# Rescheduling of the routing, row scatter, expert prefetch and residual reload around the early attention units

A Trainium2 kernel in raw Bass, reviewed for correctness before it was run.

## The reference

~~~python
import numpy as np
import jax
import jax.numpy as jnp
def _softmax(x, axis=-1):
    return jax.nn.softmax(x, axis=axis)
def _gelu(x):
    return jax.nn.gelu(x, approximate=True)
def _silu(x):
    return jax.nn.silu(x)
def _sigmoid(x):
    return jax.nn.sigmoid(x)
def _layernorm(x, axis=-1, eps=1e-05):
    m = jnp.mean(x, axis=axis, keepdims=True)
    v = jnp.var(x, axis=axis, keepdims=True)
    return (x - m) / jnp.sqrt(v + eps)
def _scatter_add(tgt, idx, src, axis=0):
    return tgt.at[idx].add(src)
def _segment_sum(src, seg, n):
    return jax.ops.segment_sum(src, seg, n)
kernel_name = 'mk_prb_d1_jaxref_r8_dca872'
def setup_inputs(seed: int=0):
    np.random.seed(seed)
    _w = jnp.asarray
    def _L0_attn_setup():
        import jax, jax.numpy as jnp
        import numpy as np
        EMB = 128
        HEADS = 16
        HEAD_SIZE = EMB // HEADS
        B, T = (2, 256)
        key = jax.random.key(seed)
        k1, k2, k3 = jax.random.split(key, 3)
        x = jax.random.normal(k1, (B, T, EMB), dtype=jnp.float32)
        w_qkv = jax.random.normal(k2, (EMB, 3 * EMB), dtype=jnp.float32) * EMB ** (-0.5)
        w_proj = jax.random.normal(k3, (EMB, EMB), dtype=jnp.float32) * EMB ** (-0.5)
        b_proj = jnp.zeros((EMB,), dtype=jnp.float32)
        return {'x': x, 'w_qkv': w_qkv, 'w_proj': w_proj, 'b_proj': b_proj}
    _L0_attn_in = _L0_attn_setup()
    def _L0_ffn_setup():
        import jax, jax.numpy as jnp
        import numpy as np
        HIDDEN = 128
        INTER = 512
        N_EXPERTS = 8
        TOP_K = 2
        INIT_STD = 0.02
        key = jax.random.key(seed)
        ks = jax.random.split(key, 6)
        x = jax.random.normal(ks[0], (2, 128, HIDDEN), dtype=jnp.float32)
        Wg = jax.random.normal(ks[1], (N_EXPERTS, HIDDEN), dtype=jnp.float32) * INIT_STD
        W1 = jax.random.normal(ks[2], (N_EXPERTS, HIDDEN, INTER), dtype=jnp.float32) * INIT_STD
        b1 = jnp.zeros((N_EXPERTS, INTER), dtype=jnp.float32)
        W2 = jax.random.normal(ks[3], (N_EXPERTS, INTER, HIDDEN), dtype=jnp.float32) * INIT_STD
        b2 = jnp.zeros((N_EXPERTS, HIDDEN), dtype=jnp.float32)
        return {'x': x, 'Wg': Wg, 'W1': W1, 'b1': b1, 'W2': W2, 'b2': b2}
    _L0_ffn_in = _L0_ffn_setup()
    _d = {'L0_attn_x': _L0_attn_in['x'], 'L0_attn_w_qkv': _L0_attn_in['w_qkv'], 'L0_attn_w_proj': _L0_attn_in['w_proj'], 'L0_attn_b_proj': _L0_attn_in['b_proj'], 'L0_ffn_Wg': _L0_ffn_in['Wg'], 'L0_ffn_W1': _L0_ffn_in['W1'], 'L0_ffn_b1': _L0_ffn_in['b1'], 'L0_ffn_W2': _L0_ffn_in['W2'], 'L0_ffn_b2': _L0_ffn_in['b2']}
    _x0 = _d['L0_attn_x']
    _d['L0_attn_x'] = jax.random.normal(jax.random.fold_in(jax.random.key(seed), 1), (4, 1024, 128), dtype=_x0.dtype)
    del _x0
    return _d
def reference(L0_attn_x, L0_attn_w_qkv, L0_attn_w_proj, L0_attn_b_proj, L0_ffn_Wg, L0_ffn_W1, L0_ffn_b1, L0_ffn_W2, L0_ffn_b2):
    def _L0_attn_ref(x, w_qkv, w_proj, b_proj):
        import jax, jax.numpy as jnp
        import numpy as np
        EMB = 128
        HEADS = 16
        HEAD_SIZE = EMB // HEADS
        B, T = (2, 256)
        Bb, Tt, C = x.shape
        qkv = x @ w_qkv
        q, k, v = jnp.split(qkv, 3, axis=-1)
        q = q.reshape(Bb, Tt, HEADS, HEAD_SIZE).transpose(0, 2, 1, 3)
        k = k.reshape(Bb, Tt, HEADS, HEAD_SIZE).transpose(0, 2, 1, 3)
        v = v.reshape(Bb, Tt, HEADS, HEAD_SIZE).transpose(0, 2, 1, 3)
        scale = HEAD_SIZE ** (-0.5)
        wei = jnp.einsum('bhqd,bhkd->bhqk', q, k) * scale
        causal = jnp.tril(jnp.ones((Tt, Tt), dtype=bool))
        wei = jnp.where(causal, wei, -jnp.inf)
        wei = jax.nn.softmax(wei, axis=-1)
        out = jnp.einsum('bhqk,bhkd->bhqd', wei, v)
        out = out.transpose(0, 2, 1, 3).reshape(Bb, Tt, C)
        out = out @ w_proj + b_proj
        return out
    def _L0_ffn_ref(x, Wg, W1, b1, W2, b2):
        import jax, jax.numpy as jnp
        import numpy as np
        HIDDEN = 128
        INTER = 512
        N_EXPERTS = 8
        TOP_K = 2
        INIT_STD = 0.02
        orig_shape = x.shape
        xt = x.reshape(-1, HIDDEN)
        T = xt.shape[0]
        logits = xt @ Wg.T
        topk_logits, topk_idx = jax.lax.top_k(logits, TOP_K)
        w = jax.nn.softmax(topk_logits, axis=-1)
        rows = jnp.arange(T)[:, None]
        gates = jnp.zeros((T, N_EXPERTS), xt.dtype).at[rows, topk_idx].add(w)
        h = jnp.einsum('th,ehi->tei', xt, W1) + b1
        h = jax.nn.gelu(h, approximate=False)
        o = jnp.einsum('tei,eih->teh', h, W2) + b2
        y = jnp.einsum('te,teh->th', gates, o)
        return y.reshape(orig_shape)
    x = L0_attn_x
    xn = _layernorm(x, axis=-1)
    x = x + _L0_attn_ref(xn, L0_attn_w_qkv, L0_attn_w_proj, L0_attn_b_proj) + _L0_ffn_ref(xn, L0_ffn_Wg, L0_ffn_W1, L0_ffn_b1, L0_ffn_W2, L0_ffn_b2)
    return x
_drawn_inputs = setup_inputs
def setup_inputs(seed=0):
    import zlib
    import numpy as np
    out = dict(_drawn_inputs(seed))
    spreads = {'L0_attn_b_proj': (0.0, 0.1), 'L0_ffn_b1': (0.0, 0.483), 'L0_ffn_b2': (0.0, 0.1)}
    factors = {}
    for name, (base, spread) in spreads.items():
        noise = np.random.default_rng([zlib.crc32(name.encode()), seed]).standard_normal(out[name].shape)
        drawn = base * np.exp(spread * noise) if base else spread * noise
        out[name] = jnp.asarray(drawn.astype(out[name].dtype))
    for name, factor in factors.items():
        out[name] = (out[name] * factor).astype(out[name].dtype)
    return out
~~~

## The kernel before

This version passed the check below.

Parts that the change does not touch are left out, as marked.

~~~python
from contextlib import ExitStack
import concourse.bass as bass
import numpy as np
from concourse import mybir
F32 = mybir.dt.float32
F32R = mybir.dt.float32r
BF16 = mybir.dt.bfloat16
I32 = mybir.dt.int32
ACT = mybir.ActivationFunctionType
ALU = mybir.AluOpType
AX = mybir.AxisListType
B, T, C = 4, 1024, 128
TOK = B * T
P = 128
NT = TOK // P
TPB = T // P
H, D = 16, 8
HG = 4
G4 = H // HG
UNITS = B * G4
E, I = 8, 512
CH = I // P
W = 512
EPS = 1e-5
SCALE = float(D) ** -0.5
LOW = -3.0e38
MASKED = -1.0e30
BK = 256
TOPK = 2
NBLK = (TOPK * TOK - E) // BK + E
GB = 4
FILL = 384
SLOTS = NBLK * BK
XW = C + 1
SPARE = 6
BACK = TOPK * TOK + SPARE * P
THR = TOK // BK
VD = D + 1
VPAD = 32
K_ID, K_MASK, K_U, K_ONE = 0, P, P + W, 2 * P + W
K_RANK = 3 * P + W
K_THR = K_RANK + E
K_LOWER = K_THR + THR
K_BLK = K_LOWER + E * E
K_DEST = K_BLK + NBLK
CONSTS = K_DEST + TOPK * NT + SPARE
SUB = [(0, j, P * j, W - P * j) for j in range(4)] + [(1, j, W, W) for j in range(4)] + \
      [(1, j, P * j, T - P * j) for j in range(4, TPB)]
NS = len(SUB)
DIAG = [s for s, (c, j, q, n) in enumerate(SUB) if q == P * j]
MAXES = [[(0, 0, P, 0), (2, 0, 3 * P, 0)], [(3, 0, W, 0)], [(1, 0, 2 * P, 0), (5, W, 2 * P, 0)]] + \
        [[(i, 0, W, 1)] for i in range(4, TPB)] + [[(4, W, P, 0), (6, W, 3 * P, 0)], [(7, W, W, 0)]]
NM = HG * len(MAXES)
HALF_M = HG * 3
EARLY_M = 18
FFN_UNIT = list(range(4, UNITS - 1))
GROUP_OF = {u: f for f, u in enumerate(FFN_UNIT)}
NGRP = len(FFN_UNIT)
FIRST = [NBLK * f // NGRP for f in range(NGRP + 1)]
VG_TILES = [[TPB * b + t for t in x] for b in range(B) for x in ((0, 1, 2), (3, 4, 5), (6, 7))]
NORM_TILES = [range(0, 4), range(4, 8)] + [range(TPB * b, TPB * b + TPB) for b in range(1, B)]
PIECES = 13
BESIDE_M = 3
ROUTE = 12
# ... lines 65 to 73 left out
def sent(lane, f):
    return len(range(lane, BK // P * FIRST[f], SPARE))
def half_of(f, i):
    return [b for b in blocks_of(f) if (b - FIRST[f]) // 2 == i]
def maxima():
    return [("max", n, m) for n in range(UNITS) for m in range(NM)]
def with_negations(group):
    return list(group) + [("negate", x[1], int(x[2] == NM - 1)) for x in group if x[2] in (HALF_M - 1, NM - 1)]
def setup_parts():
    parts = [("stats", 0), ("stats", 1), ("weights",), ("norm", 0), ("norm", 1), ("warm", -1, -3, 20)]
    parts += [("xt", 0), ("warm", -1, -2, 5), ("xt", 1), ("warm", -1, -1, 6)]
    parts += [("qk", 0, j, c) for c in range(2) for j in range(2)]
    parts += [("relay", 0)] + [("fetch", e) for e in range(E)] + [("relay", 1)]
    parts += [("vg", 0), ("stats", 2), ("norm", 2), ("vg", 1), ("vg", 2), ("stats", 3), ("norm", 3)]
    parts.append(("warm", -1, 0, 20))
    for i in range(0, EARLY_M, 2):
        parts += [("warm", -1, i + 1, 3)] + with_negations(maxima()[i:i + 2])
        if i + 2 == HALF_M:
            parts.append(("rows", 0, 0))
    return parts
BESIDE = {
    (0, 0): [("relay", 2), ("w1", 0), ("clear", 0), ("clear", 1)],
    (0, 1): [("xt", 2), ("w1", 1), ("clear", 2)],
    (0, 2): [("xt", 3), ("w1", 2), ("w1_out", 0), ("clear", 3)],
    (0, 3): [("vg", 3), ("w1", 3), ("w1_out", 1), ("clear", 4)],
    (0, 4): [("vg", 4), ("stats", 4), ("norm", 4), ("w1_out", 2), ("clear", 5)],
    (0, 5): [("vg", 5), ("xt", 4), ("w1_out", 3), ("clear", 6)],
    (0, 6): [("xt", 5), ("vg", 6), ("clear", 7)],
    (0, 7): [("vg", 7), ("w1", 4), ("clear", 8)],
    (0, 8): [("vg", 8), ("xt", 6), ("w1", 5), ("clear", 9)],
    (0, 9): [("xt", 7), ("vg", 9), ("w1", 6), ("w1_out", 4), ("clear", 10)],
    (0, 10): [("vg", 10), ("w1", 7), ("w1_out", 5), ("clear", 11)],
    (0, 11): [("vg", 11), ("w1_out", 6), ("clear", 12)],
    (1, 0): [("route", 0), ("w1_out", 7)],
    (1, 1): [("route", 1), ("route", 2)],
    (1, 2): [("route", 3)],
    (1, 3): [("route", 4), ("gate",), ("prefix",)],
    (1, 4): [("route", 5)],
    (1, 5): [("route", 6)],
    (1, 6): [("route", 7)],
    (1, 7): [("route", 8)],
    (1, 8): [("route", 9), ("route", 10)],
    (1, 9): [("route", 11)],
}
def row_phase(n, s, maxima):
    low, high = [x for x in maxima if x[2] % HG < 2], [x for x in maxima if x[2] % HG >= 2]
    first = [(low, 1), (high, 0)] if len(low) >= len(high) else [(high, 0), (low, 1)]
    parts = []
    for beside, half in first:
        parts += beside[:1] + [("scores", n, s, half)] + beside[1:]
    return parts
def counts(n):
    if n in GROUP_OF:
        rest = NM - BESIDE_M * len(blocks_of(GROUP_OF[n]))
        return [rest * (i + 1) // NS - rest * i // NS for i in range(NS)]
    first = {0: [6, 6, 6], 2: [6, 6, 6]}.get(n, [4, 4, 4])
    rest = {0: 24, 1: 18, UNITS - 1: 0}.get(n, 24)
    return first + [rest * (i + 1) // 9 - rest * i // 9 for i in range(9)]
def unit_parts(n, stream):
    parts, f, nf = [], GROUP_OF.get(n), GROUP_OF.get(n + 1)
    late_rows = []
    def take(count):
        group = with_negations([next(stream) for _ in range(count)])
        late_rows.extend(("rows",) + x[1:] for x in group if x[0] == "negate")
        return group
    def late_values():
        if n > 0:
            parts.extend([("values", n - 1, NS - 1), ("evacuate", n - 1, 1)])
    if n >= 1 and n + 2 < UNITS:
        parts.append(("relay", n + 2))
    if f is not None:
        for b in blocks_of(f):
            parts.append(("hidden", f, b))
            if b - FIRST[f] == 1:
                late_values()
            parts.extend(take(BESIDE_M))
        if f + 1 < NGRP:
            parts.append(("load_up", f + 1))
    subs = [(b, u) for b in blocks_of(f) for u in range(BK // P)] if f is not None else []
    step_of = (2, 3, 4, 5, 7, 8) if len(subs) == 6 else range(2, 2 + len(subs))
    for s in range(NS):
        due, late_rows[:] = list(late_rows), []
        group = take(counts(n)[s])
        parts.append(("step", n, s))
        only = [x for x in group if x[0] == "max"]
        parts.extend(row_phase(n, s, only[:4]))
        parts.extend(x for x in group if x not in only[:4])
        if s == 0 and f is None:
            late_values()
        if s > 0:
            parts.append(("values", n, s - 1))
        parts.extend(due)
        parts.extend(BESIDE.get((n, s), []))
        if s == 1 and n > 0:
            parts.append(("turn", n - 1, 1))
        if subs and s - 1 in step_of:
            parts.append(("send", f) + subs[step_of.index(s - 1)])
        if subs and s in step_of:
            parts.append(("down", f) + subs[step_of.index(s)])
        if s == 4:
            parts.append(("evacuate", n, 0))
        if s == 3 and n % G4 == 0 and n > 0:
            parts.append(("columns", n // G4 - 1, 1))
        if s == 6:
            parts.append(("turn", n, 0))
        if s in (5, 7) and (n == 6 or (n % G4 == 0 and n > G4)):
            parts.append(("project", 0 if n == 6 else n // G4 - 1, s // 2 - 2))
        if s in (2, 3, 4, 5) and n % G4 == 1 and n // G4 + 1 < B:
            parts.append(("qk", n // G4 + 1, s % 2, s // 2 - 1))
        if s == 8 and n % G4 == G4 - 1:
            parts.append(("columns", n // G4, 0))
        if s == 11 and n == UNITS - 1:
            parts.append(("project", B - 1, 0))
        if s == 9 and f is not None and f + 1 < NGRP:
            parts.append(("load_down", f + 1))
        if nf is not None and s == 8:
            parts.append(("load_rows", nf))
            if nf == 0:
                parts.extend([("reload",), ("load_up", 0), ("load_down", 0)])
        if nf is not None and s in (10, 11):
            parts.append(("rows_in", nf, s - 10))
        step = NS * n + s - (NS + 10)
        if 0 <= step < 22:
            parts.extend([("scatter", 0, 0)] * (TOPK * NT * (step + 1) // 22 - TOPK * NT * step // 22))
        if n == UNITS - 1 and s == 0:
            parts.extend(("fetch_back", b) for b in range(B))
        if n == UNITS - 1 and s in (2, 4, 6, 8):
            b = (2, 4, 6, 8).index(s)
            parts.append(("combine", b))
            if b < B - 1:
                parts.append(("store", b, 0))
    parts.extend(late_rows)
    return parts
def aim(n, s):
    if (n, s) == (0, 0):
        return 0
    return 2900 if n in GROUP_OF else 3300 if n == UNITS - 1 else 4000
def array_use(part):
    what = part[0]
    if what == "scores":
        return SUB[part[2]][3] // 2
    if what == "values":
        return 4 * SUB[part[2]][3]
    if what == "max":
        return W // 4
    return {"turn": 1024, "xt": 1024, "columns": 1024, "rows_in": 1024, "project": 2048, "down": 2048, "rows": 256,
            "qk": 3 * W, "vg": 9 * (C + E), "hidden": 12 * BK}.get(what, 0)
def fill(parts):
    out = []
    for i, x in enumerate(parts):
        if x[0] != "step":
            out.append(x)
            continue
        end = next((j for j in range(i + 1, len(parts)) if parts[j][0] == "step" or parts[j][0] == "hidden"), len(parts))
        n, s = x[1:]
        short = aim(n, s) - sum(array_use(y) for y in parts[i:end])
        if short > 0:
            out.append(("warm", n, s, -(-short // FILL)))
    return out
def schedule():
# ... lines 234 to 236 left out
    n = UNITS - 1
    parts += [("store", B - 1, 0), ("values", n, NS - 1), ("warm", n, NS, 4), ("evacuate", n, 1), ("turn", n, 1),
              ("warm", n, NS + 1, 4), ("columns", B - 1, 1), ("warm", n, NS + 2, 3), ("project", B - 1, 1),
              ("store", B - 1, 1)]
    parts = fill(parts)
    scatters = iter([(t, k) for k in range(TOPK) for t in range(NT)])
    return [("scatter",) + next(scatters) if x[0] == "scatter" else x for x in parts]
SCHED = schedule()
FREES = {"xt": "D", "qk": "D", "vg": "A", "max": "D", "prefix": "D", "rows": "A", "turn": "D", "columns": "A",
         "project": "D", "rows_in": "D", "down": "D"}
AUX = [x for x in SCHED if x[0] in FREES]
AUXI = {x: i for i, x in enumerate(AUX)}
NEXT_AUX = {x: next((y for y in SCHED[i:] if y[0] in FREES), None) for i, x in enumerate(SCHED) if x[0] == "warm"}
D_AFTER = {x: sum(FREES[y[0]] == "D" for y in AUX[:i + 1]) for i, x in enumerate(AUX)}
A_AFTER = {x: sum(FREES[y[0]] == "A" for y in AUX[:i + 1]) for i, x in enumerate(AUX)}
PAIRS = [x for x in SCHED if x[0] in ("scores", "hidden")]
PAIRI = {x: i for i, x in enumerate(PAIRS)}
HIGH = {x: i for i, x in enumerate(x for x in SCHED if x[0] in ("xt", "qk", "rows_in"))}
NORMS = {x: i for i, x in enumerate(x for x in SCHED if x[0] == "norm")}
STATS = {x: i for i, x in enumerate(x for x in SCHED if x[0] == "stats")}
XT = {x: i for i, x in enumerate(x for x in SCHED if x[0] == "xt")}
VALS = {x: i for i, x in enumerate(x for x in SCHED if x[0] == "values")}
EVAC = {x: i for i, x in enumerate(x for x in SCHED if x[0] == "evacuate")}
SELS = {x: i for i, x in enumerate(x for x in SCHED if x[0] == "scores" and x[2] in DIAG)}
TURNS = {x: i for i, x in enumerate(x for x in SCHED if x[0] == "turn")}
PROJ = {x: i for i, x in enumerate(x for x in SCHED if x[0] == "project")}
ROWS = {x: i for i, x in enumerate(x for x in SCHED if x[0] == "rows")}
RELAYS = [x for x in SCHED if x[0] == "relay"]
LAST_MAX = {(n, c): max(D_AFTER["max", n, m] for m in (range(HALF_M) if c == 0 else range(HALF_M, NM)))
            for n in range(UNITS) for c in range(2)}
PACED = {x: [y for y in SCHED[:i] if y[0] == "scores"][-1] for i, x in enumerate(SCHED)
         if x[0] == "scatter" and any(y[0] == "scores" for y in SCHED[:i])}
def both(table, n, s):
    return max(table["scores", n, s, half] for half in range(2)) + 1
# ... lines 271 to 279 left out
def layer_kernel(nc, x, w_qkv, w_proj, b_proj, Wg, W1, b1, W2, b2, consts, out):
    ctx = ExitStack()
    with ctx:
        def sb(name, shape, dt=F32):
            return ctx.enter_context(nc.sbuf_tensor(name, shape, dt))
        def sem(name):
            return ctx.enter_context(nc.semaphore(name))
# ... lines 287 to 291 left out
        blk_no = cst[0:1, K_BLK:K_BLK + NBLK]
        dest = [cst[:, K_DEST + NT * k:K_DEST + NT * k + NT] for k in range(TOPK)]
        spare = cst[:, K_DEST + TOPK * NT:K_DEST + TOPK * NT + SPARE]
        wall = sb("wall", [P, 3 * C + E])
        wh, wl = sb("wh", [P, 3 * C + E], F32R), sb("wl", [P, 3 * C + E], F32R)
        wp, bp = sb("wp", [P, C]), sb("bp", [P, C])
        smallT = sb("smallT", [P, 72])
        b1T, wgT = smallT[:, 0:32], smallT[:, 64:72]
        xrow = sb("xrow", [P, NT, XW])
        xn = xrow[:, :, 0:C]
        xh, xl = sb("xh", [P, TOK], F32R), sb("xl", [P, TOK], F32R)
# ... lines 303 to 306 left out
        zero = cmask[:, 0:C]
        v = sb("v", [P, NT * H * VD + VPAD])
        probs = sb("probs", [P, 2, HG, W])
        maxes, mrow = sb("maxes", [P, TPB, 2, HG]), sb("mrow", [P, 4, HG])
# ... lines 311 to 321 left out
        ysb = sb("ysb", [P, 2 * GB, C])
        r12 = sb("r12", [P, TOPK, NT])
        posi, eb = sb("posi", [P, TOPK, NT], I32), sb("eb", [1, NBLK], I32)
        w1_in = hid[:, :, :, :].rearrange("p a b c -> p (a b c)").rearrange("p (e i) -> p e i", i=I)
        zrow = ysb[:, :, :].rearrange("p a c -> p (a c)")[:, 0:SPARE * XW].rearrange("p (v c) -> p v c", c=XW)
# ... lines 327 to 331 left out
        def gtile(i):
            return tmp[:, i * NT * E:(i + 1) * NT * E].rearrange("p (t e) -> p t e", e=E)
        norms = tmp[:, 6 * NT * E:]
        stats, meanvar = (norms[:, a * NT:(a + k) * NT].rearrange("p (t s) -> p t s", s=k) for a, k in ((0, 6), (6, 2)))
        rstd, veps = norms[:, 8 * NT:9 * NT], norms[:, 9 * NT:10 * NT]
        logits, eq, first1, rest, first2, slotv = (gtile(i) for i in range(6))
        scan = [attnT[:, 416 * i:416 * i + 416].rearrange("p (t e) -> p t e", e=E) for i in range(2)]
        tmp2 = xsin[:, :, :].rearrange("p t c -> p (t c)")
# ... lines 340 to 346 left out
        sc = [ctx.enter_context(nc.psum_tensor(f"sc{i}", [P, 2, W], F32)) for i in range(2)]
        aux = [ctx.enter_context(nc.psum_tensor(f"aux{i}", [P, W], F32)) for i in range(3)]
        ov = ctx.enter_context(nc.psum_tensor("ov", [P, W], F32))
        w1_scr = nc.dram_tensor("w1_scr", [E, P, 2 * I], F32, kind="Internal").ap()
        b_scr = nc.dram_tensor("b_scr", [E, P, CH + C], F32, kind="Internal").ap()
        xs = nc.dram_tensor("xs", [SLOTS, XW], F32, kind="Internal").ap()
        ys = nc.dram_tensor("ys", [BACK, C], F32, kind="Internal").ap()
# ... lines 354 to 363 left out
        cnt_ready, dlt_ready, ex_ready, slots_ready = sem("cnt_ready"), sem("dlt_ready"), sem("ex_ready"), sem("slots_ready")
        scattered, reloaded, based, gathered = sem("scattered"), [sem(f"reloaded{b}") for b in range(B)], sem("based"), [sem(f"gathered{b}") for b in range(B)]
        relayed = [sem(f"relayed{i}") for i in range(3)]
        aux_ready, aux_d, aux_a, high_done = sem("aux_ready"), sem("aux_d"), sem("aux_a"), sem("high_done")
# ... lines 368 to 381 left out
        def _(sp):
# ... lines 383 to 396 left out
            for part in SCHED:
                what = part[0]
                if what == "relay":
                    n = part[1]
                    i, rows = n % 3, slice(32 * (n % G4), 32 * (n % G4) + 32)
                    if n < 3:
                        sp.wait_ge(zeroed, 7)
                    else:
                        sp.wait_ge(sc_ready, both(PAIRI, n - 3, NS - 1))
                    if n % G4 == 0:
                        sp.wait_ge(aux_d, D_AFTER["qk", n // G4, 1, 1])
                    for r in range(3):
                        sp.dma_start(kT[i][r:P:4, :].bitcast(F32), (kqh, kql, kqh)[r][rows, 0, :].bitcast(F32)) \
                            .then_inc(relayed[i], 16)
                        if n == 0:
                            continue
                        sp.dma_start(qT[i][r:P:4, :].bitcast(F32), (kqh, kqh, kql)[r][rows, 1, :].bitcast(F32)) \
                            .then_inc(relayed[i], 16)
                    if n >= 3:
                        sp.dma_start(qT[i][3:P:4, :].bitcast(F32), mid(zero[0:32, :], T // P)).then_inc(relayed[i], 16)
                elif what == "fetch":
                    e = part[1]
                    sp.dma_start(w1_in[:, e, :], W1[e]).then_inc(w1_loaded, 16)
                elif what == "clear":
                    i = part[1]
                    sp.wait_ge(zrow_zero, 1)
                    sp.wait_ge(dest_set, 2)
                    sp.dma_start(xs.rearrange("(g v p) c -> g p v c", p=P, v=SPARE)[i], zrow).then_inc(xs_zero, 16)
                elif what == "rows":
                    n, c = part[1:]
                    sp.wait_ge(aux_a, A_AFTER[part])
                    sp.dma_start(qT[n % 3][3:P:4, W * c:W * c + W].bitcast(F32), mT[:, :].bitcast(F32)) \
                        .then_inc(rows_set[c], 16)
                elif what == "w1_out":
                    e = part[1]
                    sp.wait_ge(w1l_done, e + 1)
                    sp.dma_start(w1_scr[e], w1b[e % GB][:, :, :].bitcast(F32).rearrange("p a i -> p (a i)")) \
                        .then_inc(w1_stored, 16)
                elif what == "reload":
                    sp.wait_ge(scattered, 16 * TOPK * NT)
                    for b in range(B):
                        sp.dma_start(res[:, TPB * b:TPB * b + TPB, :], x_v[:, b]).then_inc(reloaded[b], 16)
                elif what == "load_rows":
                    f = part[1]
                    if f == 0:
                        sp.wait_ge(scattered, 16 * TOPK * NT)
                    else:
                        sp.wait_ge(aux_ready, AUXI["rows_in", f - 1, 1] + 1)
                        sp.wait_ge(back_ready, f)
                    sp.dma_start(xsin[:, 0:2 * len(blocks_of(f)), :],
                                 xs[BK * FIRST[f]:BK * FIRST[f + 1]].rearrange("(t p) c -> p t c", p=P)) \
                        .then_inc(rows_loaded, 16)
                elif what == "load_up":
                    f = part[1]
                    if f == 0:
                        sp.wait_ge(slots_ready, 1)
                        sp.wait_ge(w1_stored, 16 * E)
                    for i, b in enumerate(blocks_of(f)):
                        if user_before(f, i):
                            sp.wait_ge(sc_ready, PAIRI[("hidden",) + user_before(f, i)] + 1)
                        experts[b] = sp.value_load(eb[0:1, b:b + 1], min_val=0, max_val=E - 1)
                        sp.dma_start(w1b[i][:, :, :].bitcast(F32).rearrange("p a i -> p (a i)"),
                                     w1_scr[bass.ds(experts[b], 1)].rearrange("o p f -> p (o f)")) \
                            .then_inc(up_loaded[i], 16)
                elif what == "load_down":
                    f = part[1]
                    if f == 0:
                        sp.wait_ge(b_stored, 32)
                    for i, b in enumerate(blocks_of(f)):
                        if user_before(f, i):
                            sp.wait_ge(aux_d, D_AFTER[("down",) + user_before(f, i) + (1,)])
                        sp.dma_start(w2b[i], W2[bass.ds(experts[b], 1)].rearrange("o (c p) h -> p (o c) h", p=P)) \
                            .then_inc(down_loaded[i], 16)
                        sp.dma_start(bias[i][:, :], b_scr[bass.ds(experts[b], 1)].rearrange("o p f -> p (o f)")) \
                            .then_inc(down_loaded[i], 16)
                elif what == "fetch_back":
                    b = part[1]
                    for lane in range(SPARE):
                        sp.wait_ge(returned[lane], 16 * sent(lane, NGRP))
                    sp.wait_ge(aux_ready, AUXI["qk", B - 1, 1, 1] + 1)
                    rows = ys[TOPK * T * b:TOPK * T * (b + 1)].rearrange("(t p k) c -> k p t c", p=P, k=TOPK)
                    for k in range(TOPK):
                        sp.dma_start(yg[k][:, TPB * b:TPB * b + TPB, :], rows[k]).then_inc(gathered[b], 16)
                elif what == "store":
                    b, c = part[1:]
                    tiles = range(TPB) if b < B - 1 else range(4 * c, 4 * c + 4)
                    if b < B - 1:
                        sp.wait_ge(comb2_done, b + 1)
                    else:
                        sp.wait_ge(aux_d, D_AFTER["project", b, c])
                    t0, m = tiles[0], len(tiles)
# ... lines 488 to 490 left out
        def _(pool):
# ... lines 492 to 499 left out
            for part in SCHED:
                what = part[0]
                if what == "stats":
# ... lines 503 to 510 left out
                    if i == 1:
# ... lines 512 to 514 left out
                        nc.gpsimd.tensor_copy(xrow[:, :, C], dest[0]).then_inc(dest_set, 1)
                elif what == "norm" and part[1] > 1:
                    i = part[1]
                    pool.wait_ge(rstd_ready, i + 1)
# ... lines 519 to 526 left out
                elif what == "w1":
                    e = part[1]
                    pool.wait_ge(w1h_done, e + 1)
                    nc.gpsimd.tensor_tensor(w1b[e % GB][:, 1, :], w1_in[:, e, :], w1b[e % GB][:, 0, :].bitcast(F32),
                                            ALU.subtract).then_inc(w1l_done, 1)
                elif what == "scatter":
                    t, k = part[1:]
                    if part in PACED:
# ... lines 535 to 539 left out
                    if (t, k) == (0, 1):
                        pool.wait_ge(scattered, 16 * NT)
                        nc.gpsimd.tensor_copy(xrow[:, :, C], dest[1]).then_inc(dest_set, 1)
                        pool.wait_ge(dest_set, 3)
                    nc.gpsimd.indirect_dma_start(
                        out=xs[:, :], out_offset=bass.IndirectOffsetOnAxis(ap=posi[:, k, t:t + 1], axis=0),
                        in_=xrow[:, t, :], in_offset=None).then_inc(scattered, 16)
                elif what == "scores" and part[2] in DIAG:
                    s, half = part[2:]
                    pool.wait_ge(sc_done, PAIRI[part] + 1)
                    block_ = probs[:, s % 2, 2 * half:2 * half + 2, 0:P]
                    nc.gpsimd.affine_select(out=block_, in_=block_, compare_op=ALU.is_ge, fill=0.0, base=0,
                                            pattern=[[0, 2], [1, P]], channel_multiplier=-1).then_inc(sel_done, 1)
                elif what == "load_up":
                    f = part[1]
                    if f <= B:
                        b = f - 1
                        if b >= 0:
# ... lines 558 to 560 left out
                            for c in range(2):
                                dst = res[:, TPB * b + 4 * c:TPB * b + 4 * c + 4, :]
                                nc.gpsimd.tensor_tensor(dst, dst, mid(bp[:, :], 4), ALU.add).then_inc(based, 1)
                elif what == "rows_in" and part[2] == 1:
                    f = part[1]
                    subs = BK // P * len(blocks_of(f))
# ... lines 567 to 579 left out
        def _(act):
# ... lines 581 to 585 left out
            one = kT[0][:, 0:1].bitcast(F32)
            nc.scalar.copy(v[:, :], one.to_broadcast([P, NT * H * VD + VPAD])).then_inc(v_ones, 1)
            for part in SCHED:
                what = part[0]
# ... lines 590 to 618 left out
                elif what == "w1":
# ... lines 620 to 624 left out
                    nc.scalar.copy(w1b[e % GB][:, 0, :], w1_in[:, e, :]).then_inc(w1h_done, 1)
                elif what == "gate":
                    act.wait_ge(dlt_ready, 1)
                    nc.scalar.activation(ex, dlt, ACT.Exp).then_inc(ex_ready, 1)
                elif what == "rows":
                    act.wait_ge(aux_ready, AUXI[part] + 1)
                    i = ROWS[part]
                    for c in range(2):
                        before = sum(1 for x, k in ROWS.items() if k < i and x[2] == c)
                        wait(act, rows_set[c], 16 * before)
                    nc.scalar.copy(mT[:, :].bitcast(F32R), bank(part)[:, 0:P]).then_inc(aux_a, 1)
                elif what == "scores":
# ... lines 637 to 641 left out
                    elif n > 0:
                        act.wait_ge(pv_done, VALS["values", n - 1, NS - 2 + s] + 1)
                    nc.scalar.activation(probs[:, s % 2, 2 * half:2 * half + 2, 0:cols], pair(part)[:, :, 0:cols],
                                         ACT.Exp).then_inc(sc_done, 1)
                elif what == "hidden":
# ... lines 647 to 650 left out
                    if user_before(f, i):
                        act.wait_ge(aux_ready, AUXI[("down",) + user_before(f, i) + (1,)] + 1)
                    else:
                        act.wait_ge(w1l_done, E)
                    for ch in range(CH):
# ... lines 656 to 659 left out
                elif what == "evacuate":
                    n, c = part[1:]
                    act.wait_ge(pv_done, VALS["values", n, 3 if c == 0 else NS - 1] + 1)
                    if ("turn", n - 1, c) in TURNS:
                        act.wait_ge(aux_ready, AUXI["turn", n - 1, c] + 1)
# ... lines 665 to 677 left out
        def _(pe):
            def aux_free(part):
                i = AUXI[part] - 3
                if i >= 0:
                    if FREES[AUX[i][0]] == "D":
                        pe.wait_ge(aux_d, D_AFTER[AUX[i]])
                    else:
                        pe.wait_ge(aux_a, A_AFTER[AUX[i]])
            def split_product(out_, wh_, wl_, mh, ml):
                nc.tensor.matmul(out_, wh_, mh, start=True, stop=False)
                nc.tensor.matmul(out_, wh_, ml, start=False, stop=False)
                return nc.tensor.matmul(out_, wl_, mh, start=False, stop=True)
            def split_tokens(dst, tok):
                nc.tensor.matmul(dst, xh[:, tok], wh[:, 2 * C:3 * C + E], start=True, stop=False)
                nc.tensor.matmul(dst, xh[:, tok], wl[:, 2 * C:3 * C + E], start=False, stop=False)
                return nc.tensor.matmul(dst, xl[:, tok], wh[:, 2 * C:3 * C + E], start=False, stop=True)
            pe.wait_ge(c_loaded, 16)
            pe.wait_ge(s_loaded, 32)
            nc.tensor.transpose(ov[:, 0:P], small, ident).then_inc(smallT_ready, 1)
            for part in SCHED:
# ... lines 698 to 722 left out
                elif what == "max":
# ... lines 724 to 728 left out
                    for i, k0, cols, _ in MAXES[s]:
                        last_ = nc.tensor.matmul(bank(part)[:, at:at + cols], qT[n % 3][rows, P * i:P * i + P],
                                                 kT[n % 3][rows, k0:k0 + cols], start=True, stop=True)
                        at += cols
                    last_.then_inc(aux_ready, 1)
                elif what == "rows":
                    pe.wait_ge(mneg_ready, ROWS[part] + 1)
                    nc.tensor.transpose(bank(part)[:, 0:P], mneg[:, :, :, :].rearrange("p h d t -> p (h d t)"), ident) \
                        .then_inc(aux_ready, 1)
                elif what == "prefix":
                    pe.wait_ge(cnt_ready, 1)
                    nc.tensor.matmul(bank(part)[:, 0:E], upper, cnt8, start=True, stop=True)
                    nc.tensor.matmul(bank(part)[:, E:2 * E], ones, cnt8, start=True, stop=True).then_inc(aux_ready, 1)
                elif what == "scores":
                    n, s, half = part[1:]
# ... lines 744 to 747 left out
                    for h in (2 * half, 2 * half + 1):
                        rows = slice(32 * h, 32 * h + 32)
                        last_ = nc.tensor.matmul(pair(part)[:, h % 2, 0:cols], kT[n % 3][rows, P * j:P * j + P],
                                                 qT[n % 3][rows, q:q + cols], start=True, stop=True)
                    last_.then_inc(sc_ready, 1)
                elif what == "values":
                    n, s = part[1:]
                    c, j, q, cols = SUB[s]
                    if j == 0 and ("evacuate", n - 1 + c, 1 - c) in EVAC:
                        pe.wait_ge(ot_evac, EVAC["evacuate", n - 1 + c, 1 - c] + 1)
                    if s in DIAG:
                        pe.wait_ge(sel_done, both(SELS, n, s))
                    else:
                        pe.wait_ge(sc_done, both(PAIRI, n, s))
                    for h in range(HG):
                        at = H * VD * (TPB * (n // G4) + j) + VD * (HG * (n % G4) + h)
                        last_ = nc.tensor.matmul(ov[32 * h:32 * h + 32, W - cols:W], v[:, at:at + 32],
                                                 probs[:, s % 2, h, 0:cols], start=(j == 0),
                                                 stop=(j == (3 if c == 0 else TPB - 1)))
                    last_.then_inc(pv_done, 1)
                elif what == "warm":
                    unit = NEXT_AUX[part]
                    if unit:
                        aux_free(unit)
                        src = kT[0] if part[2] < 0 else wh
                        if part[2] == -3:
                            pe.wait_ge(zeroed, 1)
                        for _ in range(part[3]):
                            nc.tensor.matmul(bank(unit)[:, 0:FILL], src[:, 0:P], src[:, 0:FILL], start=True, stop=True)
                elif what == "turn":
                    n, c = part[1:]
# ... lines 779 to 789 left out
                elif what == "project":
# ... lines 791 to 794 left out
                    for t in range(4):
                        tok = slice(W * c + P * t, W * c + P * t + P)
                        last_ = nc.tensor.matmul(bank(part)[:, P * t:P * t + P], attnT[:, tok], wp[:, :],
                                                 start=True, stop=True)
                    last_.then_inc(aux_ready, 1)
                elif what == "rows_in":
# ... lines 801 to 827 left out
        def _(dve):
# ... lines 829 to 833 left out
            def best(top, rank, values_):
                link(nc.vector.reduce_max(top, values_, axis=AX.X))
                link(nc.vector.tensor_tensor(eq, values_, bcast(top, E), ALU.is_equal))
                link(nc.vector.tensor_tensor(eq, eq, mid(rank8, NT), ALU.mult))
                link(nc.vector.reduce_max(rank, eq, axis=AX.X))
            def route(step):
                pre, tot = cnts[:, 0:E], cnts[:, E:2 * E]
                if step == 0:
                    dve.wait_ge(aux_a, A_AFTER["vg", len(VG_TILES) - 1])
                    nc.vector.memset(scan[0], 0.0)
                    link(nc.vector.memset(scan[1], 0.0))
                elif step == 1:
                    best(top1, c1, logits)
                elif step == 2:
                    link(nc.vector.tensor_tensor(first1, eq, bcast(c1, E), ALU.is_equal))
                    link(nc.vector.scalar_tensor_tensor(out=rest, in0=first1, scalar=LOW, in1=logits,
                                                        op0=ALU.mult, op1=ALU.add))
                elif step == 3:
# ... lines 852 to 858 left out
                elif step == 5:
                    dve.wait_ge(aux_d, D_AFTER["prefix",])
                    link(nc.vector.tensor_tensor(nbc, bcast(tot, THR), mid(thr, E), ALU.is_gt))
                    link(nc.vector.reduce_sum(nb, nbc, axis=AX.X))
# ... lines 863 to 890 left out
            def negated_maxima(n, c):
                i = 2 * n + c
                dve.wait_ge(aux_d, LAST_MAX[n, c])
                wait(dve, aux_ready, AUXI["rows", n, 0] + 1 if c else (AUXI["rows", n - 1, 1] + 1 if n else 0))
                nc.vector.reduce_max(mrow[:, :, :], maxes[:, 4 * c:4 * c + 4].rearrange("p t s h -> p t h s"),
                                     axis=AX.X).then_inc(mrow_done, 1)
# ... lines 897 to 904 left out
            for part in SCHED:
# ... lines 906 to 991 left out
                elif what == "combine":
                    b = part[1]
                    dve.wait_ge(gathered[b], 16 * TOPK)
                    if b < B - 1:
                        dve.wait_ge(aux_d, D_AFTER["project", b, 1])
# ... lines 997 to 1006 left out
_INS = ["L0_attn_x", "L0_attn_w_qkv", "L0_attn_w_proj", "L0_attn_b_proj", "L0_ffn_Wg", "L0_ffn_W1", "L0_ffn_b1",
# ... lines 1008 to 1022 left out
def kernel(**inputs):
# ... lines 1024 to 1027 left out
    for name in _INS:
        a = np.ascontiguousarray(inputs[name])
        arrays[f"in_{name}"] = a
        args.append(nc.dram_tensor(f"in_{name}", a.shape, mybir.dt.from_np(a.dtype), kind="ExternalInput").ap())
    arrays["shape_consts"] = shape_constants()
    args.append(nc.dram_tensor("shape_consts", (P, CONSTS), F32, kind="ExternalInput").ap())
    args.append(nc.dram_tensor("out_0", (B, T, C), F32, kind="ExternalOutput").ap())
# ... lines 1035 to 1038 left out
~~~

## The change

The change evens out the work in the attention units around the routed expert layer. The remaining row maxima of a unit are finished in two steps instead of three, the prefix product moves one step later, and the row scatters go mostly to the steps without a diagonal mask, where the Pool engine is freer. The first expert weights are fetched during unit 2 instead of at the end of unit 3. The four DMAs of the residual reload are spread over unit 4, so that it does not hold up the first load of scattered rows.

~~~diff
--- before.py
+++ after.py
@@ -106,10 +106,10 @@
     (0, 11): [("vg", 11), ("w1_out", 6), ("clear", 12)],
     (1, 0): [("route", 0), ("w1_out", 7)],
     (1, 1): [("route", 1), ("route", 2)],
     (1, 2): [("route", 3)],
-    (1, 3): [("route", 4), ("gate",), ("prefix",)],
-    (1, 4): [("route", 5)],
+    (1, 3): [("route", 4), ("gate",)],
+    (1, 4): [("prefix",), ("route", 5)],
     (1, 5): [("route", 6)],
     (1, 6): [("route", 7)],
     (1, 7): [("route", 8)],
     (1, 8): [("route", 9), ("route", 10)],
@@ -125,11 +125,11 @@
 def counts(n):
     if n in GROUP_OF:
         rest = NM - BESIDE_M * len(blocks_of(GROUP_OF[n]))
         return [rest * (i + 1) // NS - rest * i // NS for i in range(NS)]
-    first = {0: [6, 6, 6], 2: [6, 6, 6]}.get(n, [4, 4, 4])
+    first = {0: [9, 9], 2: [9, 9]}.get(n, [6, 6])
     rest = {0: 24, 1: 18, UNITS - 1: 0}.get(n, 24)
-    return first + [rest * (i + 1) // 9 - rest * i // 9 for i in range(9)]
+    return first + [rest * (i + 1) // 10 - rest * i // 10 for i in range(10)]
 def unit_parts(n, stream):
     parts, f, nf = [], GROUP_OF.get(n), GROUP_OF.get(n + 1)
     late_rows = []
     def take(count):
@@ -183,19 +183,20 @@
         if s == 8 and n % G4 == G4 - 1:
             parts.append(("columns", n // G4, 0))
         if s == 11 and n == UNITS - 1:
             parts.append(("project", B - 1, 0))
+        if (n, s) in ((2, 4), (2, 8)):
+            parts.append(("load_up", 0) if s == 4 else ("load_down", 0))
+        if f == 0 and s % 3 == 0:
+            parts.append(("reload", s // 3))
         if s == 9 and f is not None and f + 1 < NGRP:
             parts.append(("load_down", f + 1))
         if nf is not None and s == 8:
             parts.append(("load_rows", nf))
-            if nf == 0:
-                parts.extend([("reload",), ("load_up", 0), ("load_down", 0)])
         if nf is not None and s in (10, 11):
             parts.append(("rows_in", nf, s - 10))
-        step = NS * n + s - (NS + 10)
-        if 0 <= step < 22:
-            parts.extend([("scatter", 0, 0)] * (TOPK * NT * (step + 1) // 22 - TOPK * NT * step // 22))
+        if NS + 10 <= NS * n + s < 3 * NS + 8:
+            parts.extend([("scatter", 0, 0)] * (2 if s in DIAG else 4))
         if n == UNITS - 1 and s == 0:
             parts.extend(("fetch_back", b) for b in range(B))
         if n == UNITS - 1 and s in (2, 4, 6, 8):
             b = (2, 4, 6, 8).index(s)
@@ -432,10 +433,12 @@
                     sp.wait_ge(w1l_done, e + 1)
                     sp.dma_start(w1_scr[e], w1b[e % GB][:, :, :].bitcast(F32).rearrange("p a i -> p (a i)")) \
                         .then_inc(w1_stored, 16)
                 elif what == "reload":
-                    sp.wait_ge(scattered, 16 * TOPK * NT)
-                    for b in range(B):
+                    b = part[1]
+                    if b == 0:
+                        sp.wait_ge(scattered, 16 * TOPK * NT)
+                    if True:
                         sp.dma_start(res[:, TPB * b:TPB * b + TPB, :], x_v[:, b]).then_inc(reloaded[b], 16)
                 elif what == "load_rows":
                     f = part[1]
                     if f == 0:
~~~

## The check

The check is the build for the chip, then a run in the instruction-level simulator with its race detector on. The run must end, and the outputs must be finite and agree with the reference within bounds. The ways it can end:

A. it passes
B. a data race: two accesses to the same memory (SBUF, PSUM or DRAM) that nothing orders, a PSUM bank conflict among them
C. a semaphore race: a wait that different increments can meet, or an increment or clear that is not ordered with a wait and can change what the wait sees
D. deadlock or hang: instructions wait on each other for ever, whether the build finds the cycle, the simulator stops, or the run times out
E. NaN or inf turns up in an output or on the way
F. wrong values: finite, but they differ from the reference by more than the check allows
G. a read of memory that was never written or still holds another tile's data, or an access out of bounds
H. the build refuses the kernel: no space, an operand or instruction that the hardware rules do not allow, or a check of the builder such as low-precision accumulation
I. the chip stops the program with an error

## The review, before the run

**Counts of maxima.** `counts` still returns 12 entries, two plus ten. The sums are unchanged: 18+24 for units 0 and 2, 12+18 for unit 1, 12+24 for unit 3, 12+0 for unit 15. With 18 early maxima and 36 in each FFN unit, the stream still ends at 576. Safe.

**Negations and rows.** `("negate", n, 1)` now falls in step 1, so `("rows", n, 1)` comes at step 2, ahead of the step 4 scores that need columns W and above. The first half of the next unit completes at step 6, or step 8 in unit 1. No half closes in the step right after the other, so the wait on `AUXI["rows", n, 0]` cannot close a cycle. Safe.

**Prefix.** It precedes `("route", 5)` in the same entry, after `("route", 4)`. `dve.wait_ge(aux_d, D_AFTER["prefix",])` therefore refers to earlier DVE work. Auxiliary bank indices are recomputed from SCHED. Safe.

**Early `load_up` 0 at (2, 4).** It keeps `sp.wait_ge(slots_ready, 1)` and `sp.wait_ge(w1_stored, 16 * E)`. Route 11 is at (1, 9), and the stores from `w1b` have completed by then. Safe.

**Early `load_down` 0 at (2, 8).** It keeps `b_stored`, but loses the incidental order after the full scatter wait. That matters only if `w2b` or `bias` shares memory with something still live. The declarations are not shown, so a small race risk remains.

**Split reload.** Pool waits for `reloaded[0]` at `load_up` 1, which precedes `("reload", 0)` in SCHED. SP does not need the blocked Pool to get there. Before the reload it needs hidden scores, and no PE step before that point needs the mask of (4, 0). That order is safe. Only `b == 0` waits on `scattered`, and SP runs in order, so the later three inherit the wait.

**Scatter count, the place of least trust.** The old expression telescoped to exactly `TOPK * NT` = 64 over 22 steps. The new one is `[("scatter", 0, 0)] * (2 if s in DIAG else 4)` over `NS + 10 <= NS * n + s < 3 * NS + 8`, that is 22 to 43.

`DIAG` holds the sub-steps with `q == P * j`: s = 0 to 3 and 8 to 11. Only s = 4 to 7 give four scatters.

- Unit 1, s = 10 and 11: 2 + 2 = 4.
- Unit 2, all twelve: 8·2 + 4·4 = 32.
- Unit 3, s = 0 to 7: 4·2 + 4·4 = 24.

The total is 60. `schedule()` fills these placeholders with `next(scatters)` from a list of 64. Running short raises nothing, and the last four, (28..31, k=1), are silently dropped. The omitted lines of `schedule()` cannot supply them: the old version already placed 64, and any extra would have exhausted the iterator.

Each scatter does `.then_inc(scattered, 16)`, so the semaphore peaks at 960. Pool's own `pool.wait_ge(scattered, 16 * NT)` needs 512 and passes.

At (3, 8), `load_rows` for f = 0 executes `sp.wait_ge(scattered, 16 * TOPK * NT)`, which needs 1024. No other increment of `scattered` is visible. SP stops there, `rows_loaded` never rises, and `rows_in` for group 0 at (3, 10) has no data to go on with. PE, ACT, DVE and Pool then run dry behind it. `("reload", 0)` carries the same unreachable threshold.

Wrong values from the four lost token tiles would follow only if the wait were lower. The hang comes first. Nothing earlier in the run is visibly unordered, and the build sees a legal schedule.

Chances: A 3%, B 3%, C 1%, D 89%, E 0%, F 1%, G 1%, H 2%, I 0%.

Forecast: D

## The result

The version deadlocked.

~~~text
DeadlockException: Deadlock detected!
simulate(): machine quiescent with 58 timeline(s) still parked — deadlock:
  core 0 I-11188: parked on SemWait { wait: SyncWait { sync_type: semaphore, id: 149, ant_name: Some("high_done"), wait_mode: sem_ge_imm, wait_value: Some(17), wait_reg: None }, receive_overhead_ns: 7 }
  core 0 I-11190: parked on DeviceAcquire { device: Engine { engine: DVE, component: WAIT_STAGE }, role: OTHER, parts: DeviceParts { mask: 65535, mode: 0 } }
  core 0 I-11192: parked on DeviceAcquire { device: Engine { engine: DVE, component: WAIT_STAGE }, role: OTHER, parts: DeviceParts { mask: 65535, mode: 0 } }
  core 0 I-11194: parked on DeviceAcquire { device: Engine { engine: DVE, component: WAIT_STAGE }, role: OTHER, parts: DeviceParts { mask: 65535, mode: 0 } }
  core 0 I-11196: parked on DeviceAcquire { device: Engine { engine: DVE, component: WAIT_STAGE }, role: OTHER, parts: DeviceParts { mask: 65535, mode: 0 } }
  core 0 I-11198: parked on DeviceAcquire { device: Engine { engine: DVE, component: WAIT_STAGE }, role: OTHER, parts: DeviceParts { mask: 65535, mode: 0 } }
  core 0 I-11200: parked on DeviceAcquire { device: Engine { engine: DVE, component: WAIT_STAGE }, role: OTHER, parts: DeviceParts { mask: 65535, mode: 0 } }
  core 0 I-11202: parked on DeviceAcquire { device: Engine { engine: DVE, component: WAIT_STAGE }, role: OTHER, parts: DeviceParts { mask: 65535, mode: 0 } }
  core 0 I-11204: parked on DeviceAcquire { device: Engine { engine: DVE, component: WAIT_STAGE }, role: OTHER, parts: DeviceParts { mask: 65535, mode: 0 } }
  core 0 I-13129: parked on DeviceAcquire { device: Engine { engine: DVE, component: ISSUE_QUEUE }, role: OTHER, parts: DeviceParts { mask: 65535, mode: 0 } }
  core 0 I-1862: parked on SemWait { wait: SyncWait { sync_type: semaphore, id: 151, ant_name: Some("sc_done"), wait_mode: sem_ge_imm, wait_value: Some(95), wait_reg: None }, receive_overhead_ns: 35 }
  core 0 I-1864: parked on DeviceAcquire { device: Engine { engine: Pool, component: WAIT_STAGE }, role: OTHER, parts: DeviceParts { mask: 65535, mode: 0 } }
  core 0 I-1866: parked on DeviceAcquire { device: Engine { engine: Pool, component: WAIT_STAGE }, role: OTHER, parts: DeviceParts { mask: 65535, mode: 0 } }
  core 0 I-1868: parked on DeviceAcquire { device: Engine { engine: Pool, component: WAIT_STAGE }, role: OTHER, parts: DeviceParts { mask: 65535, mode: 0 } }
  core 0 I-266: parked on SemWait { wait: SyncWait { sync_type: semaphore, id: 133, ant_name: Some("scattered"),
~~~

## The repair

A later version passed the same check. Against the failing version:

~~~diff
--- before.py
+++ after.py
@@ -189,19 +189,19 @@
         if f == 0 and s % 3 == 0:
             parts.append(("reload", s // 3))
         if s == 9 and f is not None and f + 1 < NGRP:
             parts.append(("load_down", f + 1))
         if nf is not None and s == 8:
             parts.append(("load_rows", nf))
         if nf is not None and s in (10, 11):
             parts.append(("rows_in", nf, s - 10))
         if NS + 10 <= NS * n + s < 3 * NS + 8:
-            parts.extend([("scatter", 0, 0)] * (2 if s in DIAG else 4))
+            parts.extend([("scatter", 0, 0)] * (2 if s in DIAG and n > 1 else 4))
         if n == UNITS - 1 and s == 0:
             parts.extend(("fetch_back", b) for b in range(B))
         if n == UNITS - 1 and s in (2, 4, 6, 8):
             b = (2, 4, 6, 8).index(s)
             parts.append(("combine", b))
             if b < B - 1:
                 parts.append(("store", b, 0))
     parts.extend(late_rows)
     return parts
~~~

## Why

The fault is a count. The change replaced a schedule of scatters that sums to the right total by construction with a fixed number per step:

`if NS + 10 <= NS * n + s < 3 * NS + 8:`
`parts.extend([("scatter", 0, 0)] * (2 if s in DIAG else 4))`

With `NS` = 12 the window is unit 1 steps 10 and 11, all of unit 2, and unit 3 steps 0 to 7. `DIAG` holds the steps with `q == P*j`, which are 0 to 3 and 8 to 11.

- Unit 1 gives 2 + 2 = 4.
- Unit 2 gives 8·2 + 4·4 = 32.
- Unit 3 gives 4·2 + 4·4 = 24.

The sum is 60. There are `TOPK * NT` = 64 scatters to issue, 32 token tiles for each of two values of `k`, and the old expression telescoped to exactly that. `schedule()` replaces each placeholder with `next(scatters)`. Four unused entries of that iterator raise nothing, so the scatters of tiles 28 to 31 for `k` = 1 are never emitted.

Each scatter ends in `.then_inc(scattered, 16)`, so `scattered` stops at 960. At (3, 8) SP reaches `load_rows` for group 0 and executes `sp.wait_ge(scattered, 16 * TOPK * NT)`, which asks for 1024. Every scatter stands before that wait in the schedule and all 60 can complete. This is therefore not a cycle of engines; the wait asks for increments that no instruction makes. `("reload", 0)` carries the same threshold but stands later, in unit 4.

The message fits. One of the printed instructions is parked on `scattered`. Its engine and threshold are cut off, but Pool's own wait on that semaphore, for 16·32 = 512, lies far behind the point where Pool is parked. Of the waits on it in the code shown, that leaves SP's.

DVE is parked on `high_done` for 17. `HIGH` lists 8 `xt` parts and 8 `qk` parts (batches 0 and 1) ahead of the first `rows_in`, so 17 belongs to `("rows_in", 0, 0)` at (3, 10).

Pool is parked on `sc_done` for 95. Units 0 to 3 have 24 score pairs each and no hidden pairs, so index 94 is 72 + 22, the first pair of (3, 11). That pair follows `("rows_in", 0, 0)` in the schedule. Everything thus stops at the first part that needs the rows SP never loaded. The lines that wait on `rows_loaded` and raise `high_done` are left out, so that link is read from names and positions.

The repair changes one condition: `2 if s in DIAG and n > 1 else 4`. Unit 1's two steps now give 4 each, so the sum is 8 + 32 + 24 = 64 and `scattered` reaches 1024. This is a cure: all token tiles are sent and the wait keeps its full threshold. The repair touches no other line, and that version passed. So the new `counts`, the later `prefix`, the early `load_up` and `load_down` of group 0 and the split `reload` did not cause the hang, and none of them needed repair for the check.

What is not settled: what the four lost tiles would have done to the output had the wait been lowered to 960 (not run).

## On a chip

Yes: a semaphore that stops at 960 cannot satisfy a wait for 1024 on a chip either, so SP would stop there and the run would time out. This rests on the code's arithmetic and on the Trainium skill, "Debugging Trainium Hangs", which lists unsatisfiable semaphore waits among the causes of hangs; no chip run is shown.

## The review in hindsight

The review was right, and the step that decided it was to expand the new condition instead of trusting its shape. It evaluated `DIAG` from `SUB`, turned the window into (unit, step) pairs, and summed 4 + 32 + 24 = 60 against the 64 that the old telescoping expression guaranteed. It then followed the shortfall to `next(scatters)`, which drops the rest quietly, and on to `sp.wait_ge(scattered, 16 * TOPK * NT)`.

It also separated hang from wrong values correctly: the threshold is computed from `TOPK * NT`, not from the number of scatters emitted, so the stop comes before any missing row can matter. Its prediction that `rows_in` for group 0 would be where the other engines run dry matches the DVE wait for 17.

The race it left open for the early `load_down` did not appear: the later version keeps that move and passed with the race detector on.

## What to carry to other kernels

When a schedule hands out a fixed amount of work by a rule per step, add up the rule over the whole window and compare it with the total that the waits are computed from. A proportional formula that telescopes keeps the total as long as the window covers all of its steps, while hand-picked counts have to be summed. A placeholder list filled from an iterator hides a shortfall when the kernel is built, so an assertion that the iterator is empty is worth having there.
